# A change to a kernel

A Trainium2 kernel in raw Bass. Each change is traced through the code before it is run; then its result is given, and at the end why.

## The inputs

The reference program's inputs, by name, type and shape:

~~~text
L0_attn_x: float32 [4, 1024, 128]
L0_attn_W_in: float32 [128, 512]
L0_attn_conv_w: float32 [256, 4]
L0_attn_conv_b: float32 [256]
L0_attn_W_xproj: float32 [256, 40]
L0_attn_W_dt: float32 [8, 256]
L0_attn_b_dt: float32 [256]
L0_attn_A_log: float32 [256, 16]
L0_attn_D: float32 [256]
L0_attn_W_out: float32 [256, 128]
L0_ffn_wg: float32 [128, 8]
L0_ffn_w1: float32 [8, 128, 512]
L0_ffn_b1: float32 [8, 512]
L0_ffn_w2: float32 [8, 512, 128]
L0_ffn_b2: float32 [8, 128]
L1_attn_Wq: float32 [128, 128]
L1_attn_Wk: float32 [128, 128]
L1_attn_Wv: float32 [128, 128]
L1_attn_Wo: float32 [128, 128]
L1_attn_Wf1: float32 [128, 8]
L1_attn_Wf2: float32 [8, 128]
L1_attn_Wg1: float32 [128, 8]
L1_attn_Wg2: float32 [8, 128]
L1_attn_norm_weight: float32 [128]
L1_ffn_phi_w: float32 [2048, 128]
L1_ffn_phi_b: float32 [2048]
L1_ffn_expert_w: float32 [64, 128, 128]
L1_ffn_expert_b: float32 [64, 128]
~~~

## The kernel

This version passes the check below. Parts that the changes do not touch are left out, as marked.

~~~python
from contextlib import ExitStack
import numpy as np
import concourse.bass as bass
from concourse import mybir
F32 = mybir.dt.float32
BF16 = mybir.dt.bfloat16
U32 = mybir.dt.uint32
ALU = mybir.AluOpType
ACT = mybir.ActivationFunctionType
AX = mybir.AxisListType.X
P = 128
CHUNK = 512
EPS = 1e-5
LOWEST = -3.0e38
BATCH, TIME, D = 4, 1024, 128
TOKENS = BATCH * TIME
TILES = TOKENS // P
PER_BATCH = TIME // P
HALVES = TIME // CHUNK
CHUNKS = TOKENS // CHUNK
# ... lines 21 to 31 left out
HEADS, HD = 16, 8
NEXP, PSLOT = 64, 32
SOFT = NEXP * PSLOT
ST = SOFT // P
EPT = P // PSLOT
NH = NEXP // 2
UNITS = 2 * TILES
RING = 4
# ... lines 40 to 44 left out
def build(nc, a, out, disp, ytok):
    with ExitStack() as ctx:
# ... lines 47 to 49 left out
        def sem(name):
            if name not in sems:
                sems[name] = ctx.enter_context(nc.semaphore(name))
            return sems[name]
        def ds(start, size):
            return bass.ds(start, size)
        def repeat(eng, n, body):
            body(0, True)
            with eng.Fori(1, n) as i:
                body(i, False)
        X = sb("X", [P, TILES, D])
# ... lines 61 to 132 left out
        cut = Cut()
        cut.at = ARENA - 9 * SOFT // 2 - 2 * D
# ... lines 135 to 142 left out
        cut = Cut()
# ... lines 144 to 161 left out
        cut = Cut()
# ... lines 163 to 171 left out
        cut.at = pre
# ... lines 173 to 176 left out
        cut.at = pre
# ... lines 178 to 180 left out
        NW = 4
        dA = cut([DT, TIME])
        w = cut([NW, TIME])
        dlt = [delta, delta2]
        cut = Cut()
# ... lines 186 to 188 left out
        g_s = cut([BATCH, TIME])
        og = cut([BATCH, TIME])
# ... lines 191 to 193 left out
        kv = cut([NW, TIME])
        nrm = cut([2, CHUNK])
        head_sum = cut([HD, P])
        Wvv = cut([HD, P])
        cut = Cut()
        We = cut([NEXP, D])
        Yt = cut([ST, D])
# ... lines 201 to 204 left out
        eb = cut([ST, D])
# ... lines 206 to 211 left out
        cut.at = NEXP * D
# ... lines 213 to 216 left out
        cut.at = ring_at
# ... lines 218 to 222 left out
        cut.at = combine_at
        Ec = cut([2, ST, CHUNK])
# ... lines 225 to 230 left out
        def pbank(i, n=1):
            return ps[:, i, :] if n == 1 else ps[:, i:i + n, :].rearrange("p a b -> p (a b)")
        def over(t, n):
            return t.unsqueeze(2).to_broadcast([t.shape[0], t.shape[1], n])
        def below(i, n):
            return isinstance(i, int) and i < n
        def dispatch_loop(eng, units):
            units(0)
            units(1)
            with eng.Fori(2, UNITS // RING - 1) as i:
                units(i)
            units(UNITS // RING - 1)
        def stage_end(eng, k):
            eng.drain().then_inc(sem("stage"), 1)
            eng.wait_ge(sem("stage"), ENGINES * (k + 1))
# ... lines 246 to 260 left out
        def _(sp_):
            for b in range(BATCH):
                sp_.dma_start(X[:, PER_BATCH * b:PER_BATCH * (b + 1), :],
                              a["L0_attn_x"][b].rearrange("(j p) d -> p j d", p=P)).then_inc(sem(f"x_in{b}"), 16)
            for dst, src in loads[0]:
                sp_.dma_start(dst, src).then_inc(sem("consts0"), 16)
            def clear(m):
                for t, name in ((disp[m], "disp_zero"), (ytok[m], "ytok_zero")):
                    width = t.shape[1]
                    sp_.dma_start(t.rearrange("(p a) d -> p a d", p=P),
                                  zero[:, 0:width].unsqueeze(1).to_broadcast([P, SLOTS // P, width])).then_inc(sem(name), 16)
            sp_.wait_ge(sem("zeroed"), 1)
            clear(0)
            for dst, src in loads[1]:
                sp_.dma_start(dst, src).then_inc(sem("consts1"), 16)
            stage_end(sp_, 0)
            def experts(m, k):
                dsp = disp[m].rearrange("(e c j p) d -> p (e c) j d", c=EC, j=PER_CHUNK, p=P)
                def weights(e, b):
                    sp_.dma_start(w1s[:, b, :], a["L0_ffn_w1"][ds(e, 1), :, :].rearrange("a d h -> (a d) h"))\
                        .then_inc(sem(f"w_in{b}"), 16)
                    sp_.dma_start(w2s[:, b, :, :], a["L0_ffn_w2"][ds(e, 1), :, :].rearrange("a (k p) d -> p (a k) d", p=P))\
# ... lines 283 to 285 left out
                for g in range(TILES // PUT):
                    sp_.wait_ge(sem(f"put{g}"), 16 * K * PUT * (m + 1))
                def pair(i, first, last=False):
                    for p in range(2):
                        for c in range(EC):
                            if not (first and p == 0):
                                sp_.wait_ge(sem("d_T"), 16 * m + 4 * i + 2 * p + c - 1)
                                sp_.wait_ge(sem("y_at"), 16 * m + 4 * i + 2 * p + c - 1)
                            sp_.dma_start(dtile[:, c, :, :], dsp[:, ds(4 * i + 2 * p + c, 1), :, :].rearrange("p a j d -> p (a j) d"))\
                                .then_inc(sem(f"d_in{c}"), 16)
                        if not (first and p == 0) and not (last and p == 1):
                            sp_.wait_ge(sem("l2"), 16 * m + 4 * i + 2 * p)
                            weights(2 * i + p + 1, 1 - p)
                pair(0, True)
                with sp_.Fori(1, E // 2 - 1) as i:
                    pair(i, False)
                pair(E // 2 - 1, False, True)
                for c in range(EC):
                    sp_.wait_ge(sem(f"y_put{c}"), 16 * PER_CHUNK * E * (m + 1))
                yv = ytok[m].rearrange("(t p q) d -> p t q d", p=P, q=K)
                for g in range(TILES // GROUP):
                    sp_.dma_start(yg[:, GROUP * g:GROUP * (g + 1), :, :], yv[:, GROUP * g:GROUP * (g + 1), :, :])\
                        .then_inc(sem(f"got{g}"), 16)
                stage_end(sp_, k + 1)
            experts(0, 0)
# ... lines 311 to 330 stand in the diff
            pool.memset(mean_w[:, :], 1.0 / P).then_inc(sem("ones"), 1)
            pool.memset(ones64[:, :], 1.0).then_inc(sem("ones"), 1)
            pool.memset(eps[:, :], EPS).then_inc(sem("ones"), 1)
            stage_end(pool, 0)
            def experts(m, k):
# ... lines 336 to 354 left out
                repeat(pool, E, store)
                stage_end(pool, k + 1)
            experts(0, 0)
            def mamba(b, first):
                for n in range(DS):
                    for d in range(DT):
# ... lines 361 to 364 left out
                        if not (first and u < NW):
                            hold(pool, sem("ysum"), 32 * b + u + 1 - NW)
                        pool.tensor_tensor(w[:, u % NW, :], dtu[:, d, :], Bs[:, n % 2, :], ALU.mult)\
                            .then_inc(sem("dBu"), 1)
            repeat(pool, BATCH, mamba)
            stage_end(pool, 2)
            experts(1, 2)
            def soft(s, k):
                base = UNITS * s
                def normalise(u, r):
                    hold(pool, sem("rD"), u + 1)
                    if not below(u, RING):
                        hold(pool, sem("slotX"), u + 1 - RING)
                    pool.tensor_tensor(Dd[:, r, :].rearrange("p (n q) -> p n q", q=PSLOT),
                                       Ed[:, r, :].rearrange("p (n q) -> p n q", q=PSLOT),
                                       over(rD[:, r, :], PSLOT), ALU.mult).then_inc(sem("Dd"), 1)
                def shift(u, r):
                    hold(pool, sem("mD"), u + 1)
                    if not below(u, RING):
                        hold(pool, sem("Dd"), u + 1 - RING)
                    pool.tensor_tensor(Ed[:, r, :].rearrange("p (n q) -> p n q", q=PSLOT),
                                       Lc[:, r, :].rearrange("p (n q) -> p n q", q=PSLOT),
                                       over(mD[:, r, :], PSLOT), ALU.subtract).then_inc(sem("Es"), 1)
                def units(i):
                    for r in range(RING):
                        u = base + RING * i + r
                        shift(u, r)
                        if not below(RING * i + r, 2):
                            normalise(u - 2, (r - 2) % RING)
                dispatch_loop(pool, units)
# ... lines 395 to 401 stand in the diff
                    hold(pool, sem("kv_scan"), HD * b + v + 1)
                    pool.tensor_tensor(kv[:, v % NW, :], q_s[:, ds(b, 1), :].rearrange("p a t -> p (a t)"), kv[:, v % NW, :],
                                       ALU.mult).then_inc(sem("qS"), 1)
            repeat(pool, BATCH, gla)
            stage_end(pool, 6)
            soft(1, 6)
        @block.scalar
        def _(act):
            chain = Chain(act, "act_chain")
            act.preload_act_table_set("natural_log_exp_and_others")
            def ln_scale(n, c):
                hold(act, sem("ln_var"), 8 * n + c + 1)
                act.activation(ln_s[:, 6, ds(4 * c, 4)], ln_s[:, 5, ds(4 * c, 4)], ACT.Ln).then_inc(sem("ln_ln"), 1)
                hold(act, sem("ln_ln"), 8 * n + c + 1)
                act.activation(ln_s[:, 7, ds(4 * c, 4)], ln_s[:, 6, ds(4 * c, 4)], ACT.Exp, scale=-0.5)\
                    .then_inc(sem("ln_rstd"), 1)
            def ln_copies(n, b, h, bank):
                c = 2 * b + h
                if n in KEPT:
                    hold(act, sem("ln_x"), 8 * n + c + 1)
                    act.activation(XN[:, ds(4 * c, 4), 0:D], stage[:, h, :].rearrange("p (j d) -> p j d", d=D),
                                   ACT.Copy).then_inc(sem("ln_keep"), 1)
                hold(act, sem("ln_T"), 8 * n + c + 1)
                act.activation(XT[:, ds(b, 1), CONV_PAD + CHUNK * h:CONV_PAD + CHUNK * (h + 1)].rearrange("p a t -> p (a t)"),
                               pbank(bank), ACT.Copy).then_inc(sem("ln_XT"), 1)
            for c in range(CHUNKS):
                ln_scale(0, c)
                if c:
                    ln_copies(0, (c - 1) // 2, (c - 1) % 2, 0)
            ln_copies(0, BATCH - 1, 1, 0)
            stage_end(act, 0)
            def experts(m, k):
# ... lines 434 to 444 left out
                def chunks(i, first, last=False):
                    for p in range(2):
                        for c in range(EC):
# ... lines 448 to 453 left out
                            if not (last and p == 1 and c == EC - 1):
                                evac_T(v + 1, 1 - c)
                chunks(0, True)
                with act.Fori(1, E // 2 - 1) as i:
# ... lines 458 to 460 left out
                for c in range(CHUNKS):
                    ln_scale(n, c)
                    if c:
                        ln_copies(n, (c - 1) // 2, (c - 1) % 2, 0)
                ln_copies(n, BATCH - 1, 1, 0)
                stage_end(act, k + 1)
            experts(0, 0)
            act.preload_act_table(ACT.Silu)
            def project(b, first):
                for h in range(HALVES):
# ... lines 471 to 477 left out
                    for d in range(DT):
                        hold(act, sem("u_sb"), DT * v + d + 1)
                        if not below(v, 1):
# ... lines 481 to 498 left out
            repeat(act, BATCH, project)
# ... lines 500 to 504 left out
            def softplus(b, first, last=False):
                for h in range(HALVES):
                    v = 2 * b + h
                    more = not (last and h == 1)
# ... lines 509 to 522 left out
            with act.Fori(1, BATCH - 1) as i:
# ... lines 524 to 541 left out
            repeat(act, BATCH, scan_in)
            for c in range(CHUNKS):
                ln_scale(2, c)
                if c:
                    ln_copies(2, (c - 1) // 2, (c - 1) % 2, 6)
            ln_copies(2, BATCH - 1, 1, 6)
            stage_end(act, 2)
            experts(1, 2)
            def soft(s, k):
                base = UNITS * s
                def copy_xt(t, r):
                    if not below(t, 2):
# ... lines 554 to 556 left out
                def copy_xn(t, r):
                    if not below(t, 2):
# ... lines 559 to 561 left out
                def copy_L(u, r):
                    hold(act, sem("L"), base + u + 1)
                    if not below(u, RING):
# ... lines 565 to 567 left out
                def units(i):
                    last = isinstance(i, int) and i == UNITS // RING - 1
                    for r in range(RING):
                        u = RING * i + r
                        if not (last and r == RING - 1):
                            copy_L(u + 1, (r + 1) % RING)
                        if r % 2 == 0:
                            if not last:
                                copy_xt(2 * i + 2 + r // 2, r // 2)
                            if not below(u, 1):
# ... lines 578 to 598 left out
                for h in range(2):
                    hold(act, sem("slot_n"), 2 * s + h + 1)
                    act.activation(slotA[:, 1024 * h:1024 * (h + 1)], slotA[:, 1024 * h:1024 * (h + 1)], ACT.Tanh)\
                        .then_inc(sem("slot_t"), 1)
                stage_end(act, k + 1)
# ... lines 604 to 610 stand in the diff
                            hold(act, sem("yT_ps"), v - 1)
                        act.activation(Ec[:, c, t, :], pbank(t % 4), ACT.Exp, bias=phi_bc[:, t:t + 1])\
                            .then_inc(sem("Ec"), 1)
                def finish(v):
                    hold(act, sem("Z"), v + 1)
                    act.activation(lnz, pbank(4), ACT.Ln).then_inc(sem("lnz"), 1)
                    hold(act, sem("lnz"), v + 1)
                    act.activation(Rz, lnz, ACT.Exp, scale=-1.0).then_inc(sem("Rz"), 1)
                def copy_y(v):
                    hold(act, sem("yT_ps"), v + 1)
# ... lines 621 to 644 stand in the diff
                for h in range(HALVES):
                    v = 2 * b + h
                    hold(act, sem("low_ps"), v + 1)
                    act.activation(low[0:HD, 0, :], pbank(2)[0:HD, :], ACT.Copy).then_inc(sem("low"), 1)
                    act.activation(low[0:HD, 1, :], pbank(3)[0:HD, :], ACT.Copy).then_inc(sem("low"), 1)
# ... lines 650 to 654 left out
                    for j, t in enumerate((f_s, g_s)):
# ... lines 656 to 658 left out
            repeat(act, BATCH, gla_in)
            act.preload_act_table_set("natural_log_exp_and_others")
            def square(v, b, h, early):
                if not early:
                    hold(act, sem("ms"), v - 1)
                act.activation(sq[:, h, :], og[:, ds(b, 1), CHUNK * h:CHUNK * (h + 1)].rearrange("p a t -> p (a t)"), ACT.Square)\
                    .then_inc(sem("sq"), 1)
# ... lines 666 to 671 stand in the diff
                    if not (first and h == 0):
                        hold(act, sem("nrm"), v)
# ... lines 674 to 690 stand in the diff
        def _(dve):
            chain = Chain(dve, "dve_chain")
            dve.memset(zero[:, :], 0.0).then_inc(sem("zeroed"), 1)
            chain(dve.memset(XT[:, :, 0:CONV_PAD], 0.0))
            def ln_statistics(n, c):
                v = 8 * n + c
                for j in range(PER_CHUNK):
                    ins = dve.bn_stats(stats[:, ds(4 * c + j, 1), :].rearrange("p a b -> p (a b)"),
                                       X[:, ds(4 * c + j, 1), :].rearrange("p a b -> p (a b)"))
# ... lines 700 to 703 left out
                dve.tensor_tensor(two_mean, even(1), odd(1), ALU.add)
                dve.tensor_tensor(gap, even(1), odd(1), ALU.subtract)
                dve.tensor_tensor(m2, even(2), odd(2), ALU.add).then_inc(sem("ln_step"), 1)
                dve.wait_ge(sem("ln_step"), 3 * v + 2)
                dve.scalar_tensor_tensor(gap2, gap, 0.25, gap, ALU.mult, ALU.mult)
                dve.tensor_scalar(mean, two_mean, 0.5, None, ALU.mult)
                dve.tensor_scalar(var0, m2, 1.0 / D, EPS, ALU.mult, ALU.add).then_inc(sem("ln_step"), 1)
                dve.wait_ge(sem("ln_step"), 3 * v + 3)
                dve.tensor_tensor(var, var0, gap2, ALU.add).then_inc(sem("ln_var"), 1)
            def ln_apply(n, c, h):
                v = 8 * n + c
                dve.wait_ge(sem("ln_rstd"), v + 1)
                if not (isinstance(v, int) and v < 2):
                    dve.wait_ge(sem("ln_T"), v - 1)
                    if n in KEPT and not (isinstance(c, int) and c < 2):
                        dve.wait_ge(sem("ln_keep"), 8 * KEPT.index(n) + c - 1)
                for j in range(PER_CHUNK):
                    t = 4 * c + j
                    ins = dve.tensor_scalar(stage[:, h, D * j:D * (j + 1)], X[:, ds(t, 1), :].rearrange("p a d -> p (a d)"),
                                            ln_s[:, 8, ds(t, 1)], ln_s[:, 7, ds(t, 1)], ALU.subtract, ALU.mult)
                ins.then_inc(sem("ln_x"), 1)
            for c in range(CHUNKS):
# ... lines 726 to 728 left out
                if c:
                    ln_apply(0, c - 1, (c - 1) % 2)
            ln_apply(0, CHUNKS - 1, 1)
            dve.wait_ge(sem("consts0"), 16 * len(loads[0]))
            chain(dve.tensor_copy(tri[:, :], tri_f))
            def derive():
# ... lines 735 to 743 left out
                for j in range(3):
                    chain(dve.tensor_copy(part, rest))
                    if j == 0:
                        chain(dve.tensor_scalar(acc, part, ident[0:3, 0:1], None, ALU.mult))
                    else:
                        chain(dve.scalar_tensor_tensor(acc, part, ident[0:3, j:j + 1], acc, ALU.mult, ALU.add))
# ... lines 750 to 753 left out
            stage_end(dve, 0)
            def experts(m, k):
# ... lines 756 to 759 left out
                for q, top in enumerate((m1, m2)):
# ... lines 761 to 763 left out
                    chain(dve.tensor_tensor(g8[1], g8[0], revb, ALU.mult))
# ... lines 765 to 767 left out
                    if q == 0:
                        chain(dve.scalar_tensor_tensor(g8[2], mask[:, 0, :].rearrange("p (t e) -> p t e", e=E), LOWEST, lg,
                                                       ALU.mult, ALU.add))
# ... lines 771 to 773 left out
                chain(dve.tensor_scalar(den, e2, 1.0, None, ALU.add))
                chain(dve.reciprocal(gt1, den))
                chain(dve.tensor_tensor(gt2, e2, gt1, ALU.mult))
# ... lines 777 to 782 left out
                for e in range(E):
                    ins = dve.tensor_tensor_scan(iv[:, :, e], ones64[:, :], tv[:, :, e], 0.0, ALU.mult, ALU.add)
                chain(ins)
                chain(dve.tensor_tensor(tmp, incl, total, ALU.subtract))
                chain(dve.tensor_tensor(loc, tmp, inside, ALU.add))
                chain(dve.tensor_tensor(tmp, loc, mask.rearrange("p a b -> p (a b)"), ALU.mult))
                place, ok, lc, base, slot, far = g64[0:6]
                chain(dve.tensor_reduce(place, tmp.rearrange("p (t e) -> p t e", e=E), AX, ALU.add))
                chain(dve.tensor_scalar(ok, place, CAP + 0.5, None, ALU.is_lt))
                okv = ok.rearrange("p (a b) -> p a b", b=TILES)
                for q, g in enumerate((gt1, gt2)):
                    chain(dve.scalar_tensor_tensor(gate[:, q, :], g, 0.5, okv[:, q, :], ALU.mult, ALU.mult))
                chain(dve.tensor_scalar(lc, place, float(CAP), -1.0, ALU.min, ALU.add))
                chain(dve.tensor_scalar(base, rank.rearrange("p a b -> p (a b)"), -float(CAP), float(SLOTS), ALU.mult, ALU.add))
                chain(dve.tensor_tensor(slot, base, lc, ALU.add))
                chain(dve.tensor_scalar(far, ok, -FAR, FAR, ALU.mult, ALU.add))
                chain(dve.tensor_copy(XN[:, :, D], row_id[:, :]))
                dve.tensor_tensor(put_at, far, slot, ALU.add).then_inc(sem("slots"), 1)
                if m == 0:
                    derive()
                for g in range(TILES // PUT):
                    dve.wait_ge(sem(f"put{g}"), 16 * PUT * (K * m + 1))
                    ids = XN[:, PUT * g:PUT * (g + 1), D]
                    dve.tensor_scalar(ids, ids, 1.0, None, ALU.add).then_inc(sem("second"), 1)
                sbase = 16 * m
                def places(v, c, loaded, used):
                    rows = dtile[:, c, :, D]
                    dve.wait_ge(sem(f"d_in{c}"), 16 * loaded)
                    if not below(v, 1):
                        dve.wait_ge(sem("y_at"), v)
                    if not below(used, 1):
                        dve.wait_ge(sem(f"y_put{c}"), 16 * PER_CHUNK * used)
                    dve.tensor_scalar(empty, rows, 0.5, FAR, ALU.is_lt, ALU.mult).then_inc(sem("empty"), 1)
                    dve.wait_ge(sem("empty"), v + 1)
                    dve.scalar_tensor_tensor(y_at[:, PER_CHUNK * c:PER_CHUNK * (c + 1)], rows, -1.0, empty, ALU.add, ALU.add)\
                        .then_inc(sem("y_at"), 1)
                def chunks(i, first):
                    for p in range(2):
                        for c in range(EC):
                            r = 4 * i + 2 * p + c
                            v = sbase + r
                            for hb in (1, 3):
                                dve.wait_ge(sem("l1"), HB * v + hb + 1)
                                dve.tensor_scalar(hT[:, c, hb, :], pbank(2 + hb),
                                                  b1[:, ds(2 * i + p, 1), hb:hb + 1].rearrange("p a b -> p (a b)"), 0.0,
                                                  ALU.add, ALU.max).then_inc(sem("hT_dve"), 1)
# ... lines 829 to 832 left out
                def add_bias(v, c, e, stored):
                    dve.wait_ge(sem("l2"), v + 1)
                    if not below(stored, 1):
                        dve.wait_ge(sem(f"y_put{c}"), 16 * PER_CHUNK * stored)
                    dve.tensor_tensor(yo[:, c, :, :], pbank(6 + c).rearrange("p (j d) -> p j d", d=D),
                                      b2[:, ds(e, 1), :].to_broadcast([P, PER_CHUNK, D]), ALU.add).then_inc(sem("y_out"), 1)
# ... lines 839 to 866 left out
            def project(b, first):
                for h in range(HALVES):
                    v = 2 * b + h
                    for j in range(1, DCONV):
                        for d in range(DT):
                            dve.wait_ge(sem(f"tap{d}"), 3 * v + j)
                            dve.scalar_tensor_tensor(cacc[:, d, :], tap(d, h, j), conv_w[:, d, j:j + 1], cacc[:, d, :],
                                                     ALU.mult, ALU.add).then_inc(sem(f"conv{d}" if j == DCONV - 1 else f"tap{d}"), 1)
# ... lines 875 to 878 left out
            def deltas(b, first):
                for h in range(HALVES):
                    v = 2 * b + h
                    for d in range(DT):
                        dve.wait_ge(sem("sp1"), DT * v + d + 1)
                        dve.tensor_scalar(sp_relu[:, h, d, :], pbank(DT * h + d), b_dt[:, d:d + 1], 0.0, ALU.add, ALU.max)\
# ... lines 885 to 887 left out
                    for d in range(DT):
                        dve.tensor_tensor(dlt[d][:, ds(b * TIME + CHUNK * h, CHUNK)], sp_relu[:, h, d, :], sp_ln[:, h, d, :],
                                          ALU.add).then_inc(sem("delta"), 1)
            repeat(dve, BATCH, deltas)
# ... lines 892 to 896 left out
            def steps_times_u(b):
                for d in range(DT):
                    ins = dve.tensor_tensor(dtu[:, d, :], dlt[d][:, ds(b * TIME, TIME)],
                                            uc[:, d, ds(b, 1), :].rearrange("p a t -> p (a t)"), ALU.mult)
                ins.then_inc(sem("dtu"), 1)
            def scans(b, first, last=False):
# ... lines 903 to 906 left out
                def scale(u):
# ... lines 908 to 910 left out
                    dve.tensor_tensor(w[:, u % NW, :], w[:, u % NW, :], Cs[:, n % 2, :], ALU.mult).then_inc(sem("hC"), 1)
                for u in range(DT * DS):
# ... lines 913 to 915 left out
                    dve.tensor_tensor_scan(w[:, u % NW, :], dA[:, d, :], w[:, u % NW, :], 0.0, ALU.mult, ALU.add)\
                        .then_inc(sem("scan"), 1)
                    scale(u)
                if not last:
# ... lines 920 to 922 left out
                for d in range(DT):
                    ins = dve.scalar_tensor_tensor(ub(d), ub(d), D_skip[:, d:d + 1], pbank(4 + 2 * d, 2), ALU.mult, ALU.add)
                ins.then_inc(sem("yD"), 1)
                dve.wait_ge(sem("yD"), b + 1)
                for d in range(DT):
                    ins = dve.tensor_tensor(ub(d), ub(d), zb(d), ALU.mult)
# ... lines 929 to 931 left out
            with dve.Fori(1, BATCH - 1) as i:
                scans(i, False)
            scans(BATCH - 1, False, True)
            for c in range(CHUNKS):
                dve.wait_ge(sem("m_out"), c + 1)
                xb = X[:, 4 * c:4 * (c + 1), :]
                chain(dve.tensor_tensor(xb, xb, pbank(c % 4).rearrange("p (j d) -> p j d", d=D), ALU.add))
                dve.nop().then_inc(sem("m_add"), 1)
                ln_statistics(2, c)
                if c:
                    ln_apply(2, c - 1, (c - 1) % 2)
            ln_apply(2, CHUNKS - 1, 1)
            stage_end(dve, 2)
            experts(1, 2)
            def soft(s, k):
                base = UNITS * s
                def maxima(u, t, r):
                    dve.wait_ge(sem("Lc"), u + 1)
                    if not below(u, RING):
# ... lines 951 to 955 left out
                def sums(u, r):
                    dve.wait_ge(sem("Ed"), u + 1)
                    dve.tensor_reduce(sD[:, r, :], Ed[:, r, :].rearrange("p (n q) -> p n q", q=PSLOT), AX, ALU.add)\
# ... lines 959 to 961 left out
                def units(i):
                    for r in range(RING):
                        u = base + RING * i + r
                        maxima(u, 2 * i + r // 2, r)
                        if not below(RING * i + r, 1):
# ... lines 967 to 975 left out
                chain(dve.tensor_scalar(mCs[:, :, 0:PSLOT], mxC[:, 0, :, :], -1.0, None, ALU.mult))
                dve.scalar_tensor_tensor(mCs[:, :, PSLOT:2 * PSLOT], mxC[:, 0, :, :], -1.0, mCs[:, :, 0:PSLOT],
                                         ALU.mult, ALU.subtract).then_inc(sem("mCs"), 1)
# ... lines 979 to 982 left out
                for h in range(2):
                    dve.wait_ge(sem("slot_r"), 2 * s + h + 1)
                    dve.tensor_tensor(slotA[:, 1024 * h:1024 * (h + 1)], slotA[:, 1024 * h:1024 * (h + 1)],
                                      slotB[:, 1024 * h:1024 * (h + 1)], ALU.mult).then_inc(sem("slot_n"), 1)
                for g in range(4):
# ... lines 988 to 990 left out
                    dve.tensor_tensor(Yt[:, 4 * g:4 * (g + 1), :], pbank(4 + g).rearrange("p (s h) -> p s h", h=D),
                                      eb[:, 4 * g:4 * (g + 1), :], ALU.add).then_inc(sem("Yt"), 1)
                stage_end(dve, k + 1)
                base = CHUNKS * s
                def normalise(v, c):
                    dve.wait_ge(sem("Ec"), ST * (v + 1))
                    ec = Ec[:, c, :, :]
                    for j, (dst, lo, hi) in enumerate(((t8, ec[:, 0:8, :], ec[:, 8:16, :]), (t4, t8[:, 0:4, :], t8[:, 4:8, :]),
# ... lines 999 to 1001 left out
                        dve.tensor_tensor(dst, lo, hi, ALU.add).then_inc(sem("tree"), 1)
                    dve.wait_ge(sem("Rz"), v + 1)
                    dve.tensor_tensor(ec, ec, Rz.unsqueeze(1).to_broadcast([P, ST, CHUNK]), ALU.mult).then_inc(sem("C"), 1)
                def residual(v, i2, c):
                    dve.wait_ge(sem("y_tok"), v + 1)
                    xb = X[:, ds(8 * i2 + 4 * c, 4), :]
                    dve.scalar_tensor_tensor(xb, pbank(6).rearrange("p (j d) -> p j d", d=D), 0.5, xb, ALU.mult, ALU.add)\
                        .then_inc(sem("s_add"), 1)
                    if s == 0:
                        dve.wait_ge(sem("s_add"), v + 1)
# ... lines 1012 to 1015 left out
                with dve.Fori(1, CHUNKS // 2) as i:
                    if s == 0:
                        ln_apply(4, 2 * i - 2, 0)
                    normalise(base + 2 * i, 0)
                    residual(base + 2 * i - 1, i - 1, 1)
                    if s == 0:
# ... lines 1022 to 1032 stand in the diff
                                      Wv[:, :].rearrange("p (h v) -> p h v", v=HD)[:, :, v:v + 1].to_broadcast([P, HEADS, HD]))
            ins.then_inc(sem("Wvv"), 1)
            def gla_in(b, first):
                for h in range(HALVES):
                    v = 2 * b + h
                    for j, (t, c) in enumerate(((q_s, float(HD) ** -0.5), (k_s, 1.0))):
                        dve.wait_ge(sem("qk_sig"), 2 * v + j + 1)
                        dve.scalar_tensor_tensor(t[:, ds(b, 1), CHUNK * h:CHUNK * (h + 1)].rearrange("p a t -> p (a t)"),
                                                 pbank(j), c, sg[:, j, :], ALU.mult, ALU.mult).then_inc(sem("qk"), 1)
            with dve.Fori(0, BATCH) as i:
# ... lines 1043 to 1068 stand in the diff
                xb = X[:, ds(4 * v, 4), :]
# ... lines 1070 to 1079 stand in the diff
                    dve.scalar_tensor_tensor(nrm[:, h, :], og[:, ds(b, 1), CHUNK * h:CHUNK * (h + 1)].rearrange("p a t -> p (a t)"),
                                             norm_w[:, 0:1], rms[:, 1, :], ALU.mult, ALU.mult).then_inc(sem("nrm"), 1)
                    if not (first and h == 0):
# ... lines 1083 to 1088 stand in the diff
        def _(pe):
            pe.wait_ge(sem("ones"), 4)
            pe.wait_ge(sem("consts0"), 16 * len(loads[0]))
            def ln_turn(n, c, h, bank):
                v = 8 * n + c
                pe.wait_ge(sem("ln_x"), v + 1)
                if not (isinstance(v, int) and v == 0):
                    pe.wait_ge(sem("ln_XT"), v)
                for j in range(PER_CHUNK):
                    ins = pe.transpose(pbank(bank)[:, P * j:P * (j + 1)], stage[:, h, P * j:P * (j + 1)], ident[:, :])
                ins.then_inc(sem("ln_T"), 1)
# ... lines 1100 to 1107 left out
            for c in range(CHUNKS):
                ln_turn(0, c, c % 2, 0)
# ... lines 1110 to 1112 left out
            stage_end(pe, 0)
            def xt(b, h, shift=0):
                return XT[:, ds(b, 1), CONV_PAD + CHUNK * h - shift:CONV_PAD + CHUNK * (h + 1) - shift].rearrange("p a t -> p (a t)")
            def experts(m, k):
# ... lines 1117 to 1147 left out
                def chunks(i, first, last=False):
                    for p in range(2):
                        for c in range(EC):
# ... lines 1151 to 1154 left out
                            if not (last and p == 1 and c == 1):
# ... lines 1156 to 1159 left out
                with pe.Fori(1, E // 2 - 1) as i:
# ... lines 1161 to 1163 left out
                for c in range(CHUNKS):
                    ln_turn(2 * m + 1, c, c % 2, 0)
                stage_end(pe, k + 1)
            experts(0, 0)
            def project(b, first):
                for h in range(HALVES):
                    v = 2 * b + h
                    for d in range(DT):
                        if not (first and h == 0):
                            pe.wait_ge(sem("u_sb"), DT * (v - 1) + d + 1)
                        pe.matmul(pbank(d), W_in[:, P * d:P * (d + 1)], xt(b, h), start=True, stop=True).then_inc(sem("u_ps"), 1)
                    for d in range(DT):
                        if not (first and h == 0):
                            pe.wait_ge(sem("zs"), DT * (v - 1) + d + 1)
                        pe.matmul(pbank(2 + d), W_in[:, DI + P * d:DI + P * (d + 1)], xt(b, h), start=True, stop=True)\
# ... lines 1179 to 1181 left out
            def low_rank(v, b, h):
                pe.wait_ge(sem("uc"), DT * (v + 1))
                if not below(v, 2):
# ... lines 1185 to 1190 left out
            repeat(pe, BATCH, project)
# ... lines 1192 to 1194 left out
            def steps(b, first):
                for h in range(HALVES):
# ... lines 1197 to 1204 left out
            repeat(pe, BATCH, steps)
            pe.wait_ge(sem("pre_all"), 1)
            def spread(v, b, n, early):
                for q, name in enumerate(("Bs", "Cs")):
                    if not early:
                        pe.wait_ge(sem(name), v)
                    for h in range(HALVES):
# ... lines 1212 to 1214 left out
            def scans(b, first, last=False):
                def add(u):
                    n, d = u // DT, u % DT
                    pe.wait_ge(sem("hC"), 32 * b + u + 1)
                    if u == 0 and not first:
                        pe.wait_ge(sem("yD"), b)
                    for h in range(HALVES):
                        ins = pe.matmul(pbank(4 + 2 * d + h), ident[:, :], w[:, u % NW, CHUNK * h:CHUNK * (h + 1)],
                                        start=(n == 0), stop=(n == DS - 1))
                    ins.then_inc(sem("ysum"), 1)
                for n in range(DS):
# ... lines 1226 to 1228 left out
                    elif not last:
                        spread(v, b + 1, n + 2 - DS, False)
                    for d in range(DT):
                        add(DT * n + d)
# ... lines 1233 to 1235 left out
            with pe.Fori(1, BATCH - 1) as i:
# ... lines 1237 to 1239 left out
            for c in range(CHUNKS):
# ... lines 1241 to 1249 left out
                if c > 1:
                    ln_turn(2, c - 2, c % 2, 6)
                if c > 2:
                    gates(2, c - 3)
            for c in range(CHUNKS - 3, CHUNKS):
                if c > CHUNKS - 3:
                    ln_turn(2, c, c % 2, 6)
                gates(2, c)
            stage_end(pe, 2)
            experts(1, 2)
            def soft(s, k):
                base = UNITS * s
                def logits(u, t, r):
# ... lines 1263 to 1265 left out
                    if not below(u, 2):
# ... lines 1267 to 1281 left out
                def units(i):
                    for r in range(RING):
# ... lines 1284 to 1286 left out
                        if not below(i, 1):
                            gather(u - RING, t - 2, r, below(t - 2, 1), False)
# ... lines 1289 to 1322 left out
                stage_end(pe, k + 1)
                base = CHUNKS * s
                def logits_T(v, b, c, early):
                    for t in range(ST):
                        if not (early and t < 4):
                            pe.wait_ge(sem("Ec"), ST * v + t - 3)
                        pe.matmul(pbank(t % 4), phiT[:, P * t:P * (t + 1)], xt(b, c), start=True, stop=False)
                        pe.matmul(pbank(t % 4), row128[:, :],
                                  mCT[0:64, ds(b * TIME + CHUNK * c, CHUNK)], start=False, stop=True).then_inc(sem("LT"), 1)
# ... lines 1332 to 1334 left out
                def combine(v, c, early):
                    pe.wait_ge(sem("C"), v + 1)
                    if not early:
                        pe.wait_ge(sem("yT"), v)
                    for t in range(ST):
                        ins = pe.matmul(pbank(5), Yt[:, t, :], Ec[:, c, t, :], start=(t == 0), stop=(t == ST - 1))
                    ins.then_inc(sem("yT_ps"), 1)
                def turn_y(v, early):
                    pe.wait_ge(sem("yT"), v + 1)
                    if not early:
                        pe.wait_ge(sem("s_add"), v)
                    for j in range(PER_CHUNK):
                        ins = pe.transpose(pbank(6)[:, P * j:P * (j + 1)], yT[:, P * j:P * (j + 1)], ident[:, :])
# ... lines 1348 to 1355 stand in the diff
                with pe.Fori(1, CHUNKS // 2) as i:
# ... lines 1357 to 1365 stand in the diff
                turn_y(base + CHUNKS - 1, False)
# ... lines 1367 to 1373 stand in the diff
                    v = 2 * b + h
                    if not (first and h == 0):
                        pe.wait_ge(sem("low"), 2 * v)
                    pe.matmul(pbank(2)[0:HD, :], Wf1[:, :], xt(b, h), start=True, stop=True)
                    pe.matmul(pbank(3)[0:HD, :], Wg1[:, :], xt(b, h), start=True, stop=True).then_inc(sem("low_ps"), 1)
                    for j, W in enumerate((Wq, Wk)):
                        if not (first and h == 0):
                            pe.wait_ge(sem("qk"), 2 * (v - 1) + j + 1)
                        pe.matmul(pbank(j), W[:, :], xt(b, h), start=True, stop=True).then_inc(sem("qk_ps"), 1)
                    pe.wait_ge(sem("low"), 2 * (v + 1))
                    for j, W in enumerate((Wf2, Wg2)):
                        if not (first and h == 0):
                            pe.wait_ge(sem("fg"), 2 * (v - 1) + j + 1)
                        pe.matmul(pbank(4 + j), W[:, :], low[0:HD, j, :], start=True, stop=True).then_inc(sem("fg_ps"), 1)
# ... lines 1388 to 1406 stand in the diff
                    for h in range(HALVES):
# ... lines 1408 to 1420 stand in the diff
                    pe.wait_ge(sem("rms0"), v - 1)
                pe.matmul(pbank(h), head_mean[:, :], sq[:, h, :], start=True, stop=True).then_inc(sem("ms"), 1)
# ... lines 1423 to 1428 stand in the diff
                    if not first:
                        pe.wait_ge(sem("a_add"), v - 1)
                    for j in range(PER_CHUNK):
# ... lines 1432 to 1445 stand in the diff
    i = np.arange(P)
    f = np.float32
    hs = np.zeros((P, HD, P), f)
    for v in range(HD):
        for h in range(HEADS):
            hs[h * HD:(h + 1) * HD, v, h * HD + v] = 1.0
    return {
# ... lines 1453 to 1458 left out
        "k_head_mean": (i[:, None] // HD == i[None, :] // HD).astype(f) / HD,
# ... lines 1460 to 1489 left out
~~~

## The check

Each version is built for the chip and then run in the instruction-level simulator with its race detector on. The run must end, and the outputs must be finite and agree with the reference within bounds. A version can fail by a data race, a semaphore race, a deadlock, NaN or inf, wrong values, a read of memory that it has not written, or a refusal by the build. The simulator fills memory that was never written with NaN and refuses most reads of bytes that still belong to an earlier tile.

## Change 1, to the kernel above

~~~diff
--- before.py
+++ after.py
@@ -311,20 +311,24 @@
             clear(1)
             stage_end(sp_, 2)
             experts(1, 2)
-            def soft(k):
+            def soft(k, last=False):
                 sp_.dma_start(We, a["L1_ffn_expert_w"].rearrange("n d h -> d n h")).then_inc(sem("we"), 16)
                 ebs = a["L1_ffn_expert_b"].rearrange("(s j) h -> j s h", j=EPT)
                 for j in range(EPT):
                     sp_.dma_start(eb[PSLOT * j:PSLOT * (j + 1), :, :], ebs[j].partition_broadcast(PSLOT))\
                         .then_inc(sem("we"), 16)
                 stage_end(sp_, k + 1)
-                stage_end(sp_, k + 2)
+                if not last:
+                    stage_end(sp_, k + 2)
             soft(3)
             sp_.dma_start(head_sum, a["k_head_sum"]).then_inc(sem("head_sum"), 16)
             stage_end(sp_, 6)
-            soft(6)
-            sp_.dma_start(out.rearrange("b (j p) d -> p (b j) d", p=P), X[:, :, :]).then_inc(sem("x_out"), 16)
-            sp_.wait_ge(sem("x_out"), 16)
+            soft(6, True)
+            for c in range(CHUNKS):
+                sp_.wait_ge(sem("s_add"), CHUNKS + c + 1)
+                sp_.dma_start(out.rearrange("b (j p) d -> p (b j) d", p=P)[:, 4 * c:4 * (c + 1), :], X[:, 4 * c:4 * (c + 1), :])\
+                    .then_inc(sem("x_out"), 16)
+            sp_.wait_ge(sem("x_out"), 16 * CHUNKS)
         @block.gpsimd
         def _(pool):
             pool.memset(onesb[:, :], 1.0).then_inc(sem("ones"), 1)
@@ -395,7 +399,8 @@
                 for r in (2, 3):
                     normalise(base + UNITS - RING + r, r)
                 stage_end(pool, k + 1)
-                stage_end(pool, k + 2)
+                if s == 0:
+                    stage_end(pool, k + 2)
             soft(0, 3)
             def gla(b, first):
                 for v in range(HD):
@@ -604,7 +609,7 @@
                 act.preload_act_table_set("natural_log_exp_and_others")
                 def exp_T(v, c, first, before=None):
                     for t in range(ST):
-                        if before and t == ST // 2:
+                        if before and t == ST - 4:
                             ln_scale(4, 2 * before[0] + before[1])
                         hold(act, sem("LT"), ST * v + t + 1)
                         if t == 0 and not first:
@@ -621,24 +626,27 @@
                     act.activation(yT, pbank(5), ACT.Copy).then_inc(sem("yT"), 1)
                 base = CHUNKS * s
                 exp_T(base, 0, True)
+                exp_T(base + 1, 1, True)
                 finish(base)
-                exp_T(base + 1, 1, True)
                 copy_y(base)
                 finish(base + 1)
                 with act.Fori(1, CHUNKS // 2) as i:
                     for c in range(2):
                         v = base + 2 * i + c
                         exp_T(v, c, False, (i - 1, c) if s == 0 else None)
+                        copy_y(v - 1)
                         if s == 0:
                             ln_copies(4, i - 1, c, 7)
-                        copy_y(v - 1)
                         finish(v)
+                if s == 0:
+                    ln_scale(4, CHUNKS - 2)
                 copy_y(base + CHUNKS - 1)
                 if s == 0:
-                    for c in range(2):
-                        ln_scale(4, CHUNKS - 2 + c)
-                        ln_copies(4, BATCH - 1, c, 7)
-                stage_end(act, k + 2)
+                    ln_copies(4, BATCH - 1, 0, 7)
+                    ln_scale(4, CHUNKS - 1)
+                    ln_copies(4, BATCH - 1, 1, 7)
+                if s == 0:
+                    stage_end(act, k + 2)
             soft(0, 3)
             act.preload_act_table(ACT.Sigmoid)
             def gla_in(b, first):
@@ -666,6 +674,8 @@
             def head_norm(b, first, last=False):
                 for h in range(HALVES):
                     v = 2 * b + h
+                    if not below(v, 2):
+                        ln_scale(5, v - 2)
                     hold(act, sem("ms"), v + 1)
                     act.activation(rms[:, 0, :], pbank(h), ACT.Ln, bias=eps[:, :]).then_inc(sem("rms0"), 1)
                     hold(act, sem("rms0"), v + 1)
@@ -674,17 +684,17 @@
                     act.activation(rms[:, 1, :], rms[:, 0, :], ACT.Exp, scale=-0.5).then_inc(sem("rms"), 1)
                     if not (last and h == 1):
                         square(v + 1, b + h, 1 - h, first and h == 0)
-                    if not (first and h == 0):
-                        ln_scale(5, v - 1)
-                        ln_copies(5, b if h else b - 1, 1 - h, 7)
+                    if not below(v, 2):
+                        ln_copies(5, b - 1, h, 7)
             hold(act, sem("og"), BATCH)
             square(0, 0, 0, True)
             head_norm(0, True)
             with act.Fori(1, BATCH - 1) as i:
                 head_norm(i, False)
             head_norm(BATCH - 1, False, True)
-            ln_scale(5, CHUNKS - 1)
-            ln_copies(5, BATCH - 1, 1, 7)
+            for h in range(HALVES):
+                ln_scale(5, CHUNKS - 2 + h)
+                ln_copies(5, BATCH - 1, h, 7)
             stage_end(act, 6)
             soft(1, 6)
         @block.vector
@@ -1022,11 +1032,13 @@
                         ln_apply(4, 2 * i - 1, 1)
                     normalise(base + 2 * i + 1, 1)
                     residual(base + 2 * i, i, 0)
+                if s == 0:
+                    ln_apply(4, CHUNKS - 2, 0)
                 residual(base + CHUNKS - 1, CHUNKS // 2 - 1, 1)
                 if s == 0:
-                    ln_apply(4, CHUNKS - 2, 0)
                     ln_apply(4, CHUNKS - 1, 1)
-                stage_end(dve, k + 2)
+                if s == 0:
+                    stage_end(dve, k + 2)
             soft(0, 3)
             for v in range(HD):
                 ins = dve.tensor_copy(Wvv[:, v, :].rearrange("p (h k) -> p h k", k=HD),
@@ -1043,26 +1055,26 @@
                 gla_in(i, False)
             dve.wait_ge(sem("fg"), 2 * CHUNKS)
             dve.wait_ge(sem("qk"), 2 * CHUNKS)
+            def gated(b):
+                dve.wait_ge(sem("osum"), HD * (b + 1))
+                dve.tensor_tensor(og[:, ds(b, 1), :].rearrange("p a t -> p (a t)"), g_s[:, ds(b, 1), :].rearrange("p a t -> p (a t)"),
+                                  pbank(4, 2), ALU.mult).then_inc(sem("og"), 1)
             def gla(b, first):
                 kb = k_s[:, ds(b, 1), :].rearrange("p a t -> p (a t)")
                 fb = f_s[:, ds(b, 1), :].rearrange("p a t -> p (a t)")
-                def outer(v):
+                for v in range(HD):
                     n = HD * b + v
                     dve.wait_ge(sem("vb"), n + 1)
-                    if not (first and v < NW):
+                    if not below(n, NW):
                         dve.wait_ge(sem("osum"), n + 1 - NW)
                     dve.tensor_tensor(kv[:, v % NW, :], kb, pbank(2 * (v % 2), 2), ALU.mult).then_inc(sem("kv"), 1)
-                outer(0)
-                for v in range(HD):
-                    if v + 1 < HD:
-                        outer(v + 1)
-                    dve.wait_ge(sem("kv"), HD * b + v + 1)
+                    dve.wait_ge(sem("kv"), n + 1)
                     dve.tensor_tensor_scan(kv[:, v % NW, :], fb, kv[:, v % NW, :], 0.0, ALU.mult, ALU.add)\
                         .then_inc(sem("kv_scan"), 1)
-                dve.wait_ge(sem("osum"), HD * (b + 1))
-                dve.tensor_tensor(og[:, ds(b, 1), :].rearrange("p a t -> p (a t)"), g_s[:, ds(b, 1), :].rearrange("p a t -> p (a t)"),
-                                  pbank(4, 2), ALU.mult).then_inc(sem("og"), 1)
+                    if v == 1 and not first:
+                        gated(b - 1)
             repeat(dve, BATCH, gla)
+            gated(BATCH - 1)
             dve.wait_ge(sem("og"), BATCH)
             def attended(v, h):
                 dve.wait_ge(sem("a_out"), v + 1)
@@ -1070,10 +1082,11 @@
                 dve.tensor_tensor(xb, xb, pbank(2 + h).rearrange("p (j d) -> p j d", d=D), ALU.add).then_inc(sem("a_add"), 1)
                 dve.wait_ge(sem("a_add"), v + 1)
                 ln_statistics(5, v)
-                ln_apply(5, v, h)
             def head_norm(b, first):
                 for h in range(HALVES):
                     v = 2 * b + h
+                    if not below(v, 2):
+                        ln_apply(5, v - 2, h)
                     dve.wait_ge(sem("rms"), v + 1)
                     if not (first and v < 2):
                         dve.wait_ge(sem("a_out"), v - 1)
@@ -1083,6 +1096,8 @@
                         attended(v - 1, 1 - h)
             repeat(dve, BATCH, head_norm)
             attended(CHUNKS - 1, 1)
+            ln_apply(5, CHUNKS - 2, 0)
+            ln_apply(5, CHUNKS - 1, 1)
             stage_end(dve, 6)
             soft(1, 6)
         @block.tensor
@@ -1348,8 +1363,8 @@
                     ins.then_inc(sem("y_tok"), 1)
                 e0 = s == 0
                 logits_T(base, 0, 0, True)
+                logits_T(base + 1, 0, 1, False)
                 total(base)
-                logits_T(base + 1, 0, 1, False)
                 combine(base, 0, e0)
                 total(base + 1)
                 turn_y(base, e0)
@@ -1357,9 +1372,9 @@
                     for c in range(2):
                         v = base + 2 * i + c
                         logits_T(v, i, c, False)
+                        combine(v - 1, 1 - c, False)
                         if s == 0:
                             ln_turn(4, 2 * (i - 1) + c, c, 7)
-                        combine(v - 1, 1 - c, False)
                         total(v)
                         turn_y(v - 1, False)
                 combine(base + CHUNKS - 1, 1, False)
@@ -1367,7 +1382,8 @@
                 if s == 0:
                     for c in range(2):
                         ln_turn(4, CHUNKS - 2 + c, c, 7)
-                stage_end(pe, k + 2)
+                if s == 0:
+                    stage_end(pe, k + 2)
             soft(0, 3)
             def gla_in(b, first):
                 for h in range(HALVES):
@@ -1388,19 +1404,18 @@
             repeat(pe, BATCH, gla_in)
             pe.wait_ge(sem("fg"), 2 * CHUNKS)
             pe.wait_ge(sem("qk"), 2 * CHUNKS)
-            def gla(b, first):
-                def values(v):
-                    n = HD * b + v
-                    if not (first and v < 2):
-                        pe.wait_ge(sem("kv"), n - 1)
-                    if v == 0 and first:
-                        pe.wait_ge(sem("Wvv"), 1)
-                    for h in range(HALVES):
-                        ins = pe.matmul(pbank(2 * (v % 2) + h), Wvv[:, v, :], xt(b, h), start=True, stop=True)
-                    ins.then_inc(sem("vb"), 1)
-                def add(v):
-                    if v == 0 and first:
-                        pe.wait_ge(sem("head_sum"), 16)
+            def values(n, b, v):
+                if not below(n, 2):
+                    pe.wait_ge(sem("kv"), n - 1)
+                for h in range(HALVES):
+                    ins = pe.matmul(pbank(2 * (v % 2) + h), Wvv[:, v, :], xt(b, h), start=True, stop=True)
+                ins.then_inc(sem("vb"), 1)
+            def gla(b, first, last=False):
+                for v in range(HD):
+                    if v + 2 < HD:
+                        values(HD * b + v + 2, b, v + 2)
+                    elif not last:
+                        values(HD * b + v + 2, b + 1, v + 2 - HD)
                     pe.wait_ge(sem("qS"), HD * b + v + 1)
                     if v == 0 and not first:
                         pe.wait_ge(sem("og"), b)
@@ -1408,13 +1423,14 @@
                         ins = pe.matmul(pbank(4 + h), head_sum[:, v, :], kv[:, v % NW, CHUNK * h:CHUNK * (h + 1)],
                                         start=(v == 0), stop=(v == HD - 1))
                     ins.then_inc(sem("osum"), 1)
-                values(0)
-                values(1)
-                for v in range(HD):
-                    if v + 2 < HD:
-                        values(v + 2)
-                    add(v)
-            repeat(pe, BATCH, gla)
+            pe.wait_ge(sem("Wvv"), 1)
+            pe.wait_ge(sem("head_sum"), 16)
+            values(0, 0, 0)
+            values(1, 0, 1)
+            gla(0, True)
+            with pe.Fori(1, BATCH - 1) as i:
+                gla(i, False)
+            gla(BATCH - 1, False, True)
             def mean_square(v, h, early):
                 pe.wait_ge(sem("sq"), v + 1)
                 if not early:
@@ -1423,6 +1439,8 @@
             def head_norm(b, first, last=False):
                 for h in range(HALVES):
                     v = 2 * b + h
+                    if not below(v, 2):
+                        ln_turn(5, v - 2, h, 7)
                     if not (last and h == 1):
                         mean_square(v + 1, 1 - h, first and h == 0)
                     pe.wait_ge(sem("nrm"), v + 1)
@@ -1432,14 +1450,13 @@
                         ins = pe.matmul(pbank(2 + h)[:, P * j:P * (j + 1)], nrm[:, h, P * j:P * (j + 1)], Wo[:, :],
                                         start=True, stop=True)
                     ins.then_inc(sem("a_out"), 1)
-                    if not (first and h == 0):
-                        ln_turn(5, v - 1, 1 - h, 7)
             mean_square(0, 0, True)
             head_norm(0, True)
             with pe.Fori(1, BATCH - 1) as i:
                 head_norm(i, False)
             head_norm(BATCH - 1, False, True)
-            ln_turn(5, CHUNKS - 1, 1, 7)
+            for h in range(HALVES):
+                ln_turn(5, CHUNKS - 2 + h, h, 7)
             stage_end(pe, 6)
             soft(1, 6)
 def constants():
~~~

### Trace

1. Hunks in order.
- SP `soft`: second barrier skipped when `last`; the single output DMA becomes eight, each behind `s_add` (`X`, `out`, `x_out`).
- Pool: `stage_end(pool, k + 2)` only for `s == 0`.
- ACT `exp_T`: embedded `ln_scale` moves from t=8 to t=12.
- ACT `soft`: `exp_T(base + 1)` before `finish(base)`; `copy_y` before `ln_copies`; tail reordered (`yT`, bank 7, `XT`).
- ACT `head_norm`: LN work of chunk v-1 becomes v-2, in two pieces.
- DVE `soft` tail: `ln_apply(4, 6)` before the last `residual`.
- DVE `gla`: look-ahead `outer` removed; `gated(b-1)` runs after v=1 of the next batch (`kv`, `og`, banks 4-5).
- DVE `attended` loses `ln_apply`; `head_norm` gets it for v-2.
- PE `soft`: `logits_T(base + 1)` before `total(base)`; `combine` before `ln_turn`.
- PE `gla`: `values` runs two ahead across batches (banks 0-3 use of 2,3 and 0,1; `Wvv`, `kv`).
- PE `head_norm`: `ln_turn` for v-2 first.

2. Barriers. `stage_end` waits `ENGINES * (k + 1)`. For s=1, k=6, number 8 is dropped by SP (`last`), Pool, ACT, DVE and PE alike, while number 7 stays on all. For s=0, number 5 stays everywhere and the following stage remains 6. No engine waits for an absent arrival.

3. Output DMAs. Does chunk c leave before its final write? `residual` writes `X[:, ds(8 * i2 + 4 * c, 4), :]` and increments `s_add`. The s=0 pass gives 8 increments; with s=1, v=8 writes chunk 0 and makes 9, v=15 writes chunk 7 and makes 16. SP waits `CHUNKS + c + 1` = 9..16, one writer engine, in order. Nothing printed after s=1's residual writes `X`. The rearranged slice covers four of 32 token tiles, 128 partitions, and the eight DRAM ranges are disjoint. The only `x_out` wait is for 128, the full sum, so no partial DMA count is used.

4. Start of the combine, base=0. PE: `logits_T(0)`, `logits_T(1)`, `total(0)`, `combine(0)`, `total(1)`, `turn_y(0)`. ACT: 16 exps, 16 more, `finish(0)`, `copy_y(0)`, `finish(1)`. `logits_T(1)` with early False waits `Ec` >= 16+t-3, so t=0 waits 13 (bank 0's last reader is exp 12, the 13th). ACT's second `exp_T` needs only `LT`. It fills `Ec[:, 1]`, not the half that `normalise(0, 0)` reads. The lines of `total` and DVE's prologue are left out; the printed order needs `total(0)` only for `finish(0)`, which now comes after the second `exp_T` on ACT just as `total(0)` comes after `logits_T(1)` on PE. No cycle shows.

Can `total(1)` overwrite bank 4, or `finish(1)` overwrite `Rz`, too soon? `combine(0)` waits `C` >= 1, and `C` is raised by the multiply that reads `Rz`, itself after `lnz` read bank 4. `total(1)` follows `combine(0)`, so both are released. For s=1 the values shift by 8 and `combine(8)` waits `yT` >= 8, met by the last copy of s=0.

5. Middle trip, i=1, c=0, v=2. At t=12 ACT stops for `ln_var` of chunk 0. Is PE held with it? ACT has made 12 exps of v=2, `Ec` = 44; logits t=15 waits 32+12=44, so all 16 logits issue. `ln_var` of chunk 0 comes from `residual(0)`, which waits `y_tok` from `turn_y(0)`, already before the loop on PE. Then DVE `ln_apply(4, 0)` gets `ln_rstd`, PE `combine(1)` has `C` from `normalise(1)`, ACT `copy_y(1)` gets `yT_ps`, `ln_turn` feeds `ln_copies`, then `total(2)` feeds `finish(2)`. The order of the two engines matches.
At c=1, v=3, ACT at t=12 needs chunk 1's variance: DVE `normalise(2)` has `Rz` from `finish(2)`, then `residual(1)` takes `turn_y(1)`, the last PE work of c=0. This is available.
`copy_y(1)` overwrites `yT`, which `turn_y(0)` read: its hold on `yT_ps` >= 2 is signalled by `combine(1)`, issued after `turn_y(0)`; the Trainium skill's TensorE page says matmuls complete in program order. `ln_copies` rewrites `XT` of chunk v-2 only after `LT` of chunk v.

6. Tail of `soft(0)`. ACT: `ln_scale(4, 6)`, `copy_y(7)`, `ln_copies(6)`, `ln_scale(7)`, `ln_copies(7)`. Chunk 6's variance is produced by `residual(6)` in the last DVE trip. DVE `ln_apply(6)` follows without needing `y_tok` 8. PE `combine(7)`, `turn_y(7)`, `ln_turn(6)`, `ln_turn(7)` take `C` 8, `yT` 8, `ln_x` 39, 40. `residual(7)` comes before `ln_apply(7)`, and `ln_scale(7)` after `ln_copies(6)`. Every wait has an earlier supplier.

7. `gla`, PE. First `values(0)`, `values(1)` skip the bank wait; `values(2)` waits `kv` >= 1, that is, DVE's multiply for n=0 has read its banks. At b=0, v=6: n=8, batch 1, v index 0, waits `kv` >= 7 (n=6's read of banks 0-1). At v=7: n=9 waits 8. The middle batch uses register b with the same sums; `last` suppresses n=32, 33. Total 32 `vb`. `Wvv` and `head_sum` are waited first.
DVE, batch 1: n=8 waits `osum` >= 5 (slot 0 last used by n=4); n=9 waits 6; then `gated(0)` waits `osum` >= 8.

8. Can that pair lock? PE's add for n=8 waits `og` >= 1, given by `gated(0)`. `gated(0)` needs add n=7, which waits `qS` 8, from Pool after `kv_scan` 8, all in batch 0. PE's `values(10)` before add 8 needs `kv` >= 9, raised by DVE's n=8 before `gated(0)`. n=10 on DVE then needs `vb` 11 and `osum` 7, both present. The start=True matmul into banks 4-5 sits behind `og`, so the DVE read cannot collide. After the repeat, `gated(3)` brings `og` to 4. The scan's in-place read has `wait_ge(sem("kv"), n + 1)`.

9. `head_norm`, v=2. ACT `ln_scale(5, 0)` needs `attended(0)`, run by DVE in trip v=1 after `a_out` 1 from PE's trip 0. DVE trip 2 `ln_apply(5, 0, 0)`; PE trip 2 `ln_turn(5, 0, 0, 7)` waits `ln_x` 41 and `ln_XT` 40, the five earlier norms' total. ACT's `ms` 3 was issued in PE's trip 1, ahead of that turn. PE's `mean_square(3)` needs `sq` 4, which ACT issues before its `ln_copies` of trip 2. `ln_copies(5, b - 1, h)` gives chunk 2b-2+h = v-2, matching `ln_scale(5, v - 2)`.
Is `stage[:, h]` safe? Chunk parity equals h, and `ln_apply` waits `ln_T` >= v-1, the turn two chunks back, and `ln_keep` for ACT's copy out of `stage` two chunks back. `XT` has no reader left, since `values` finished before `og`.
Last: trips leave chunks 6 and 7; ACT, DVE and PE each do both, in that order, with `attended(7)` before DVE's pair. Counts close at 48.

10. At the end of the head norm, chunk 7's statistics now run before an unfinished `ln_apply` of chunk 6. The printed `ln_s` columns are `ds(4 * c, 4)`, so rows 7 and 8 of different chunks are distinct; lines 700-703 naming the scratch are left out. `ln_rstd` orders `ln_apply` after the `X` add and the mean through `ln_var`.

11. Weighing. No fault was met. The riskiest new access is `gated(b - 1)` reading banks 4-5 while PE is already in the next batch; `pe.wait_ge(sem("og"), b)` ahead of the first add closes it. Remaining risk lies in the omitted `total` and DVE prologue. The forecast is a pass.

Verdict before the run: it passes the check (chance of passing: 88 in 100).

### Result

The version passed the check.

## Why change 1 passed

A near version deadlocked:

~~~text
DeadlockException: Deadlock detected!
simulate(): machine quiescent with 64 timeline(s) still parked — deadlock:
  core 0 I-11432: parked on SemWait { wait: SyncWait { sync_type: semaphore, id: 202, ant_name: Some("Ec"), wait_mode: sem_ge_imm, wait_value: Some(17), wait_reg: None }, receive_overhead_ns: 29 }
  core 0 I-1403: parked on SemWait { wait: SyncWait { sync_type: semaphore, id: 109, ant_name: Some("stage"), wait_mode: sem_ge_imm, wait_value: Some(30), wait_reg: None }, receive_overhead_ns: 8 }
[cut]
~~~

From that version to this one:

~~~diff
--- before.py
+++ after.py
@@ -627,6 +627,6 @@
                 base = CHUNKS * s
                 exp_T(base, 0, True)
+                exp_T(base + 1, 1, True)
                 finish(base)
-                exp_T(base + 1, 1, True)
                 copy_y(base)
                 finish(base + 1)
~~~

The place most easily broken is the start of the combine in `soft`. PE now issues `logits_T(base + 1, 0, 1, False)` before `total(base)`. With early False its waits are `ST * v + t - 3`: for v=1 they are 13 to 16 at t=0 to 3, all met by the first `exp_T`, then 17 at t=4, which needs the first exponential of chunk 1.

In the passing version ACT runs `exp_T(base + 1, 1, True)` ahead of `finish(base)`, so `Ec` climbs past 17, PE finishes its logits, reaches `total(base)`, and `finish(base)` can get `Z`.

In the near version `finish(base)` stood first. It holds for `Z` >= 1, which `total(base)` serves, and on PE that comes after the logits parked on `Ec` >= 17. Each engine waits for the other. The message shows exactly "Ec" with wait_value 17. The wait on `stage` at 30 fits `ENGINES * (k + 1)` for the barrier after the first `soft`, with five engines. The cut message prints no `Z` wait, so ACT's half of the cycle is read from the code.

The rule is from the code: each engine takes its instructions in order, so PE and ACT must not each wait for what the other issues only after its own wait. Neither version was run on a chip.

The trace in hindsight. The forecast was right. Step 4 decided it: it puts `finish(0)` after the second `exp_T` on ACT "just as `total(0)` comes after `logits_T(1)` on PE", the pairing the near version lacked. It did not take the wait to t=4, value 17, where the order bites. Its closing weight went to `gated(b - 1)`, a real risk that the `og` wait does close. Steps 4 and 10 rest partly on left-out lines: `total`, the DVE prologue, and the scratch of lines 700-703. The pass settles those doubts for the check, not for a chip.

To carry over. When one engine's producer block is moved ahead of another block, find the first semaphore value in it that the consumer engine's old order cannot supply, and check that the consumer was reordered to match.
